# A change to a kernel

A Trainium2 kernel in raw Bass. Each change is traced through the code before it is run; then its result is given, and at the end why.

## The inputs

From the reference program:

~~~python
kernel_name = 'mk_decoder_postln_d1_seqx_r8_7aa371'
~~~

The reference program's inputs, by name, type and shape:

~~~text
x: float32 [2, 256, 256]
ctx_512: float32 [2, 512, 64]
L0_attn_Wq_down: float32 [64, 256]
L0_attn_bq_down: float32 [64]
L0_attn_Wkv_down: float32 [64, 256]
L0_attn_bkv_down: float32 [64]
L0_attn_Wq_up: float32 [128, 64]
L0_attn_bq_up: float32 [128]
L0_attn_Wk_up: float32 [128, 64]
L0_attn_bk_up: float32 [128]
L0_attn_Wv_up: float32 [256, 64]
L0_attn_bv_up: float32 [256]
L0_attn_Wo: float32 [256, 256]
L0_attn_bo: float32 [256]
L0_xattn_Wq: float32 [2048, 256]
L0_xattn_w_kc_q: float32 [16, 128, 192]
L0_xattn_w_kc_kv: float32 [16, 128, 64]
L0_xattn_W_qr: float32 [16, 192, 64]
L0_xattn_W_kr: float32 [16, 64, 64]
L0_xattn_Wo: float32 [256, 2048]
L0_ffn_gate: float32 [8, 256]
L0_ffn_expert_bias: float32 [8]
L0_ffn_w1: float32 [8, 128, 256]
L0_ffn_w2: float32 [8, 256, 128]
L0_ffn_w3: float32 [8, 128, 256]
L0_ffn_shared_w1: float32 [128, 256]
L0_ffn_shared_w2: float32 [256, 128]
L0_ffn_shared_w3: float32 [128, 256]
~~~

## The kernel

This version passes the check below. Parts that the changes do not touch are left out, as marked.

~~~python
from contextlib import ExitStack
import concourse.bass as bass
from concourse import mybir
F32 = mybir.dt.float32
F32R = mybir.dt.float32r
BF16 = mybir.dt.bfloat16
ACT = mybir.ActivationFunctionType
ALU = mybir.AluOpType
AX = mybir.AxisListType
P = 128
D = 256
T = 512
NT = T // P
SEQ = 256
NH = 16
HD = 16
NQUAD = NH // 4
NPAIR = NH // 2
LK = 512
DC = 64
NKC = LK // P
NE = 8
EPS = 1e-5
KROWS = 3 * HD
NUNIT = 2 * NPAIR
NGRP = 2 * NQUAD
ALAG = 2
PK = 776
LATE_STACKS = [(0, 3), (1, 0), (1, 1), (1, 2)]
def product_slots():
    slots = {}
    for p in range(NPAIR):
        fast = p < 4
        i, j = (p // 2, 2 * (p % 2)) if fast else (p - 2, 1)
        for step, q, at in [("E", p + 2, j), ("M", p, j if fast else j + 1), ("G", p + 1, j + 1 if fast else j + 2)]:
            if q < NPAIR:
                slots.setdefault((i, at), []).append((step, q))
    return slots
PRODUCTS = product_slots()
SH = 792
LAG = 2
NQ = 2 * LAG + 1
JOBS = ([(0, -1)] + [(0, e) for e in range(4)] + [(1, -1)] + [(0, e) for e in range(4, NE)]
        + [(1, e) for e in range(NE)])
LAST0 = 9
def decoder_layer(nc, xT_in, pk_in, rope_in, spread_in, wE_in, wcT_in, wq_in, bv_up, xn_in, bo, wop_in, wu_in, sh_in,
                  kv_in, w13_in, w2_in, out):
    stack = ExitStack()
    with stack:
        def sb(name, shape, dt=F32, scope=stack):
            return scope.enter_context(nc.sbuf_tensor(name, shape, dt))
        def sem(name):
            return stack.enter_context(nc.semaphore(name))
# ... lines 54 to 66 left out
        x_nat = sb("x_nat", [P, NT, D])
# ... lines 68 to 73 left out
        KA = sb("KA", [P, 2 * LK], F32R)
        KB = sb("KB", [DC + 4, 2 * LK], F32R)
# ... lines 76 to 99 left out
        CT = sb("CT", [P, NQUAD, T], scope=early)
        CN = sb("CN", [P, NQUAD, T], scope=early)
# ... lines 102 to 113 left out
        QS = sb("QS", [P, NPAIR, T], F32R, scope=early)
        KS = sb("KS", [P, NPAIR, T], F32R, scope=early)
# ... lines 116 to 124 left out
        kv_raw, kvc_sb, kvs_sb = kvp[:, 0:8], kvp[:, 8:12], kvp[:, 12:16]
        late = ExitStack()
        ctxn = sb("ctxn", [P, NPAIR, T], scope=late)
        x2 = sb("x2", [P, NT, D], scope=late)
        x2T = sb("x2T", [P, 2, T], scope=late)
        y = sb("y", [P, NT, D], scope=late)
        xe = sb("xe", [P, 2, NE, 2, SEQ], BF16, scope=late)
        pick = sb("pick", [P, NE, P], F32R, scope=late)
        pick_f = sb("pick_f", [P, NE], scope=late)
        gate_rows = sb("gate_rows", [P, 2, SEQ], F32R, scope=late)
        ghl = sb("ghl", [P, NT, 2 * NE], F32R, scope=late)
        gates = sb("gates", [P, 4, SEQ], scope=late)
        sil = sb("sil", [P, 3, SEQ], scope=late)
        hid = sb("hid", [P, 3, SEQ], BF16, scope=late)
        hsh = sb("hsh", [P, 2, SEQ], scope=late)
        before = sb("before", [P, NE, NE], scope=late)
        gexp = sb("gexp", [P, NT, NE], scope=late)
        gsc = sb("gsc", [P, 4, NT, NE], scope=late)
        cmp = sb("cmp", [P, NT, NE, 2, NE], scope=late)
        w13T = sb("w13T", [P, NE, 2, 2, P], BF16, scope=late)
        w2T = sb("w2T", [P, NE, D], BF16, scope=late)
        sb("behind_moe", [P, 4416 - 3584], scope=late)
        QA = sb("QA", [P, NQ, 2, SEQ], F32R, scope=late)
        QB = sb("QB", [DC + 4, NQ, 2, SEQ], F32R, scope=late)
        xmneg = sb("xmneg", [P, 4, 2, 2], scope=late)
        xmhi = sb("xmhi", [P, 4, 2, 2], F32R, scope=late)
        xmsplit = sb("xmsplit", [P, 4, 2, 2, 2], scope=late)
        psums = sb("psums", [P, 2, 512], scope=late)
        xrcp = sb("xrcp", [P, 2, SEQ], scope=late)
        late.close()
        ps = stack.enter_context(nc.psum_tensor("ps", [P, 8, 512], F32))
        ld_x = sem("ld_x")
        ld_pk = sem("ld_pk")
        ld_rope = sem("ld_rope")
        ld_spread = sem("ld_spread")
        ld_bv = sem("ld_bv")
        ld_bo = sem("ld_bo")
# ... lines 162 to 203 left out
        E_ps = sem("E_ps")
        E_out = sem("E_out")
        G_ps = sem("G_ps")
        G_out = sem("G_out")
        M_ps = sem("M_ps")
        M_out = sem("M_out")
        U_ps = sem("U_ps")
        U_out = sem("U_out")
        kv_rot = sem("kv_rot")
        kvT_ps = sem("kvT_ps")
        kvT_sb = sem("kvT_sb")
        kvT_lo = sem("kvT_lo")
        xbo = sem("xbo")
        proj_ps = [sem(f"proj_ps{k}") for k in range(2)]
        r_sb = [sem(f"r_sb{k}") for k in range(3)]
        st_sb = [sem(f"st_sb{k}") for k in range(3)]
        mv_sb = [sem(f"mv_sb{k}") for k in range(3)]
        ve_sb = [sem(f"ve_sb{k}") for k in range(3)]
        rstd_sb = [sem(f"rstd_sb{k}") for k in range(3)]
        norm_sb = [sem(f"norm_sb{k}") for k in range(3)]
        nT_ps = [sem(f"nT_ps{k}") for k in range(2)]
        nT_sb = [sem(f"nT_sb{k}") for k in range(2)]
        q_ps = sem("q_ps")
        qhi_sb = sem("qhi_sb")
        qlo_sb = sem("qlo_sb")
        qzero = sem("qzero")
        xmax_ps = sem("xmax_ps")
        xmax_sb = sem("xmax_sb")
        xmhi_sb = sem("xmhi_sb")
        xmsplit_sb = sem("xmsplit_sb")
        xmT_ps = sem("xmT_ps")
        xm_sb = sem("xm_sb")
        xexp_ps = sem("xexp_ps")
        xexp_sb = sem("xexp_sb")
        xadd_sb = sem("xadd_sb")
        xlast_sb = sem("xlast_sb")
        xsum_done = sem("xsum_done")
        xpv_done = sem("xpv_done")
# ... lines 242 to 261 left out
        def _(sp):
            sp.dma_start(xT[:], xT_in).then_inc(ld_x, 16)
            sp.dma_start(pk[:], pk_in).then_inc(ld_pk, 16)
            sp.dma_start(spread_f[:], spread_in).then_inc(ld_spread, 16)
            sp.dma_start(rope[:], rope_in).then_inc(ld_rope, 16)
            def product_weights(g):
                pairs, hs = slice(2 * g, 2 * g + 2), slice(4 * g, 4 * g + 4)
                sp.dma_start(wE[:, pairs, :], wE_in[:, pairs, :]).then_inc(ld_wg[g], 16)
                sp.dma_start(wcT[:, hs], wcT_in[:, hs]).then_inc(ld_wg[g], 16)
                sp.dma_start(wq[:, hs, :], wq_in[:, hs, :]).then_inc(ld_wg[g], 16)
            product_weights(0)
            sp.dma_start(bv_row[:], bv_up.rearrange("(a n) -> a n", a=1).broadcast_to([P, D])).then_inc(ld_bv, 16)
            product_weights(1)
            product_weights(2)
            product_weights(3)
            sp.dma_start(x_nat[:], xn_in).then_inc(ld_xn, 16)
            sp.dma_start(bo_row[:], bo.rearrange("(a n) -> a n", a=1).broadcast_to([P, D])).then_inc(ld_bo, 16)
            sp.dma_start(WoPT[:], wop_in).then_inc(ld_wop, 16)
            sp.wait_ge(kv_rot, 10)
            for g in range(4):
                hs = slice(4 * g, 4 * g + 4)
                sp.dma_start(wu[:, hs, :], wu_in[:, hs, :]).then_inc(ld_wu[g], 16)
            sp.dma_start(sh[:], sh_in).then_inc(ld_sh, 16)
            out_rows = out.rearrange("b (u p) d -> p (b u) d", p=P)
            for t in range(NT):
                sp.wait_ge(norm_sb[2], t + 1)
                sp.dma_start(out_rows[:, t, :], y[:, t, :]).then_inc(stored, 16)
            sp.wait_ge(stored, 16 * NT)
        @block.gpsimd
        def _(pool):
            g = nc.gpsimd
            pool.dma_start(kvp[:], kv_in).then_inc(ld_kv, 16)
            g.memset(ident[:], 0.0).then_inc(consts, 1)
            pool.wait_ge(consts, 1)
            g.affine_select(out=ident[:], in_=ident[:], pattern=[[-1, P]], compare_op=ALU.not_equal, fill=1.0,
                            base=0, channel_multiplier=1).then_inc(consts, 1)
# ... lines 298 to 323 left out
            for b in range(2):
                bs = slice(NKC * b, NKC * b + NKC)
                H = DC // 2
# ... lines 327 to 340 left out
            for t in range(NT):
                g.tensor_tensor(x_nat[:, t, :], x_nat[:, t, :], bo_row[:], ALU.add).then_inc(xbo, 1)
            def reciprocal_root(k, t):
                pool.wait_ge(mv_sb[k], t + 1)
                g.tensor_tensor(rstd[:, k, t, 0:1], mv[:, k, t, 1:2], eps_col[:], ALU.add).then_inc(ve_sb[k], 1)
                pool.wait_ge(ve_sb[k], t + 1)
                g.tensor_tensor(rstd[:, k, t, 1:2], rstd[:, k, t, 0:1], mhalf[:], ALU.pow).then_inc(rstd_sb[k], 1)
# ... lines 348 to 352 left out
            def blank_maxima(n):
                pool.wait_ge(q_ps, n + 1)
                g.memset(QB[DC:DC + 4, n % NQ, :, :].bitcast(F32), 0.0).then_inc(qzero, 1)
                pool.wait_ge(qzero, n + 1)
            blank_maxima(0)
# ... lines 358 to 399 left out
            def scaled(k):
                pool.wait_ge(gates_sb, k // 2 + 1)
                e = 4 * (k // 2) + 2 + k % 2
                g.tensor_tensor(xe[:, 1, e], x2T[:, :, SEQ:2 * SEQ], gates[:, k, :].unsqueeze(1).broadcast_to([P, 2, SEQ]),
                                ALU.mult).then_inc(xe_pool, 1)
# ... lines 405 to 410 left out
        def up_bank(q):
            return 4 + q % 3
        def gates_bank(b, v):
            return (7, 6)[v % 2] if b == 0 else (7, 1)[v % 2]
        def xe_ready(b, e):
            if b == 0:
                return xe_dve, e + 1
            k = 2 * (e // 4) + e % 2 + 1
            return (xe_pool, k) if e // 2 % 2 else (xe_dve, NE + k)
        def query_bank(n):
            return 5 if n == 1 else 6
        @block.tensor
        def _(pe):
            def bank(k):
                return ps[:, k, :]
            def keep_busy(count, k):
                for _ in range(count):
                    pe.matmul(ps[:, k, 0:2 * P], busy[:, 0:P], busy[:], start=True, stop=True)
# ... lines 429 to 437 left out
            for swap in range(2):
                for kq in range(2):
                    rows = slice(DC * kq, DC * kq + DC)
                    pe.matmul(bank(4 + 2 * kq + swap), WuT[rows, swap, :], lat[rows, :], start=True, stop=True).then_inc(up_ps, 1)
            def values(t0):
                if t0 == 0:
                    pe.wait_ge(half_sb, 1)
                else:
                    pe.wait_ge(v_sb, 1)
                for k in range(2):
                    t = t0 + k
                    mm = pe.matmul(ps[:, 4, k * D:k * D + D], lat[0:DC, t * P:(t + 1) * P], WvT, start=True, stop=True)
                mm.then_inc(v_ps, 1)
            def stack_tiles(n, qs, first_bank):
                half, kq = n // 2, n % 2
                pe.wait_ge(hi_sb, n + 1)
                pe.wait_ge(lo_sb, n + 1)
                for part, src in enumerate([dhi, dlo]):
                    for k, q in enumerate(qs):
                        rows = slice(32 * q, 32 * q + 32)
                        mm = pe.matmul(bank(first_bank + k), spread[rows, kq, part, :], src[rows, kq, half, :], start=(part == 0),
                                       stop=(part == 1), tile_position=(32 * q, 0))
                mm.then_inc(stack_ps, 1)
# ... lines 461 to 468 left out
            def late_stack(m):
                n, s = 2 + m // 2, m % 2
                if m == 0:
                    pe.wait_ge(stack_act, 2)
                    pe.wait_ge(stack_dve, 2)
                elif s == 0:
                    pe.wait_ge(stack_dve, 2 + m // 2)
                else:
                    pe.wait_ge(stack_act, 3 + m // 2)
                stack_tiles(n, range(2 * s, 2 * s + 2), 2)
# ... lines 479 to 493 left out
            def attn_maxT(i):
                if i == 0:
                    pe.wait_ge(consts, 2)
                pe.wait_ge(mpad_sb, i + 1)
                pe.wait_ge(M_out, 2 if i == 0 else min(NPAIR, i + 3))
                for pr in range(2):
                    for u in range(2):
                        mm = pe.transpose(ps[:, 7, pr * SEQ + u * P:pr * SEQ + (u + 1) * P], mpad[:, i % 2, u, pr, :], ident[:])
                mm.then_inc(mT_ps, 1)
            def attn_exp(i, pr):
                b, g = i // NQUAD, i % NQUAD
                n = 2 * i + pr
                if pr == 0:
                    pe.wait_ge(mT_sb, i + 1)
                if n >= 1:
                    pe.wait_ge(exp_sb, 2 * n)
                for kc in range(2):
                    for par in range(2):
                        r = slice(64 * par, 64 * par + KROWS + 2)
                        mm = pe.matmul(ps[:, 2 + par, kc * SEQ:(kc + 1) * SEQ],
                                       KS[r, 2 * g + pr, b * SEQ + kc * P:b * SEQ + (kc + 1) * P],
                                       QS[r, 2 * g + pr, b * SEQ:(b + 1) * SEQ], start=True, stop=True)
                mm.then_inc(exp_ps, 1)
# ... lines 517 to 530 left out
            def attn_sum(i):
                b, g = i // NQUAD, i % NQUAD
                if i == 0:
                    pe.wait_ge(consts, 7)
                pe.wait_ge(ct_sb, i + 1)
                pe.matmul(ps[:, 4, SEQ:2 * SEQ], sel[:], CT[:, g, b * SEQ:(b + 1) * SEQ], start=True, stop=True).then_inc(sum_ps, 1)
            def attn_proj(t, o, gs):
                pe.wait_ge(cn_sb, NQUAD * (t // 2 + 1))
                if t == 0:
                    pe.wait_ge(ld_wop, 16)
                for g in gs:
                    mm = pe.matmul(o, CN[:, g, t * P:(t + 1) * P], WoPT[:, g, :], start=(g == 0), stop=(g == NQUAD - 1))
                if NQUAD - 1 in gs:
                    mm.then_inc(proj_ps[0], 1)
            def normed_T(k, src, t, bank_no):
                pe.wait_ge(norm_sb[k], t + 1)
                for c in range(2):
                    mm = pe.transpose(ps[:, bank_no, c * P:(c + 1) * P], src[:, t, c * P:(c + 1) * P], ident[:])
                mm.then_inc(nT_ps[k], 1)
            def context_T(b):
                if b == 0:
                    pe.wait_ge(kv_rot, 10)
                    pe.wait_ge(consts, 2)
                    pe.wait_ge(v_sb, 2)
                else:
                    pe.wait_ge(kvT_sb, 2)
                    pe.wait_ge(kvT_lo, 1)
                for j in range(NKC):
                    mm = pe.transpose(ps[:, 4, j * P:(j + 1) * P],
                                      kv_dup[:, NKC * b + j, :, :].rearrange("p s d -> p (s d)"), ident[:])
                mm.then_inc(kvT_ps, 1)
            def step_E(p):
                if p % 2 == 0:
                    pe.wait_ge(ld_wg[p // 2], 48)
                if p == 0:
                    pe.wait_ge(rot_sin, 1)
                if p >= 1:
                    pe.wait_ge(E_out, p)
                for c in range(2):
                    mm = pe.matmul(ps[0:96, 5, c * P:(c + 1) * P], wE[:, p, P + 96 * c:P + 96 * c + 96], wE[:, p, 0:P],
                                   start=True, stop=True)
                mm.then_inc(E_ps, 1)
            def step_G(p):
                pe.wait_ge(E_out, p + 1)
                if p == 0:
                    pe.wait_ge(half_sb, 2)
                if p >= 1:
                    pe.wait_ge(G_out, p)
                for k in range(2):
                    for c in range(2):
                        mm = pe.matmul(ps[:, 6, DC * k:DC * k + DC], wcT[:, 2 * p + k, c, :], E_sb[:, p % 2, c, DC * k:DC * k + DC],
                                       start=(c == 0), stop=(c == 1))
                mm.then_inc(G_ps, 1)
            def step_M(p):
# ... lines 585 to 589 left out
                if p in (2, 4, 5, 6, 7):
                    pe.wait_ge(mT_sb, max(1, p - 2))
                for c in range(2):
                    for k in range(2):
# ... lines 594 to 596 left out
            def step_U(v, o):
                pe.wait_ge(ld_wu[v], 16)
                for p in range(2):
                    for k in range(2):
                        h = 4 * v + 2 * p + k
                        mm = pe.matmul(o[DC * k:DC * k + DC, p * D:(p + 1) * D], wu[:, h, D:D + DC], wu[:, h, 0:D],
                                       start=True, stop=True)
                mm.then_inc(U_ps, 1)
# ... lines 605 to 608 left out
            for i in range(NGRP + 1):
                for j in range(4):
# ... lines 611 to 637 left out
                    if i == 6 and j == 1:
                        pe.wait_ge(E_out, NPAIR)
                        step_U(0, bank(5))
                    if i == 7 and j == 1:
                        pe.wait_ge(U_out, 1)
                        step_U(1, bank(5))
                    if i == 7 and j == 2:
                        pe.wait_ge(G_out, NPAIR)
# ... lines 646 to 649 left out
                    if i == 8 and j < 2:
                        if j == 0:
                            pe.wait_ge(max_sb, 2 * NGRP)
                        step_U(2 + j, bank(j))
                    if i == 8 and j >= 2:
                        normed_T(0, x1, j - 2, 8 - j)
            def query(n):
                b, p = n // NPAIR, n % NPAIR
                if n == 0:
                    pe.wait_ge(nT_sb[0], 2)
                    pe.wait_ge(U_out, NPAIR // 2)
                    pe.wait_ge(M_out, NPAIR)
                if n == NPAIR:
                    pe.wait_ge(nT_sb[0], 4)
                if n >= 2:
                    pe.wait_ge(qlo_sb, 2 * n)
                if n >= 3:
                    pe.wait_ge(xm_sb, 2 * (n - 2))
                for c in range(2):
                    mm = pe.matmul(ps[:, query_bank(n), 0:SEQ], M_sb[:, c, p, :], x1T[:, c, b * SEQ:(b + 1) * SEQ], start=(c == 0), stop=(c == 1))
                mm.then_inc(q_ps, 1)
            def xmax(n, r):
                b = n // NPAIR
                hh, qt = r // 2, r % 2
                u = 4 * n + r
                s = n % NQ
                if r == 0:
                    pe.wait_ge(qzero, n + 1)
                    pe.wait_ge(qhi_sb, 4 * n + 4)
                    pe.wait_ge(qlo_sb, 2 * n + 2)
                if u >= 2:
                    pe.wait_ge(xmax_sb, u - 1)
                q = slice(qt * P, qt * P + P)
                o = bank(u % 2)
                pe.matmul(o, QA[:, s, hh, q], KA[:, b * LK:(b + 1) * LK], start=True, stop=False)
                pe.matmul(o, QB[:, s, hh, q], KB[:, b * LK:(b + 1) * LK],
                          start=False, stop=True).then_inc(xmax_ps, 1)
            def xmaxT(n):
                pe.wait_ge(xmsplit_sb, n + 1)
                pe.wait_ge(qlo_sb, 2 * min(NUNIT, n + 3))
                if n >= 1:
                    pe.wait_ge(xm_sb, 2 * n)
                for qt in range(2):
                    mm = pe.transpose(ps[0:4, 6, qt * P:(qt + 1) * P],
                                      xmsplit[:, n % 4, qt, :, :].rearrange("p h s -> p (h s)"), ident[:])
                mm.then_inc(xmT_ps, 1)
            def xexp(n, kc):
                b = n // NPAIR
                u = NKC * n + kc
                s = n % NQ
                if kc == 0:
                    pe.wait_ge(xm_sb, 2 * n + 2)
                if u == 0:
                    pe.wait_ge(exp_sb, 4 * NGRP)
                if u >= 2:
                    pe.wait_ge(xexp_sb, u - 1)
                k0 = b * LK + kc * P
                o = bank(2 + u % 2)
                pe.matmul(o, KA[:, k0:k0 + P], QA[:, s, :, :], start=True, stop=False)
                pe.matmul(o, KB[:, k0:k0 + P], QB[:, s, :, :], start=False, stop=True).then_inc(xexp_ps, 1)
            def xsum(n):
                if n == NUNIT - 1:
                    pe.wait_ge(xlast_sb, NKC - 1)
                else:
                    pe.wait_ge(xadd_sb, 3 * n + 3)
                for hh in range(2):
                    mm = pe.matmul(ps[DC * hh:DC * hh + DC, 4 + n % 2, SEQ:2 * SEQ], ones64[:],
                                   psums[:, n % 2, hh * SEQ:(hh + 1) * SEQ], start=True, stop=True)
                mm.then_inc(xsum_done, 1)
            def xpv(n, kc):
                b = n // NPAIR
                pe.wait_ge(xexp_sb, NKC * n + kc + 1)
                if kc == 0 and n < 2:
                    pe.wait_ge(sums_sb, NGRP)
                if kc == 0 and n >= 2:
                    pe.wait_ge(ctxn_sb, n - 1)
                for hh in range(2):
                    mm = pe.matmul(ps[DC * hh:DC * hh + DC, 4 + n % 2, 0:SEQ], kv_dup[:, NKC * b + kc, 0, :],
                                   probs[:, n % 2, kc, hh * SEQ:(hh + 1) * SEQ], start=(kc == 0), stop=(kc == NKC - 1))
                if kc == NKC - 1:
                    mm.then_inc(xpv_done, 1)
            def out_proj(t, p):
                o = ps[:, 7, 0:SEQ] if t < 2 else ps[:, t - 2, 0:SEQ]
                pe.wait_ge(ctxn_sb, NPAIR * (t // 2) + p + 1)
                if t == 1 and p == 0:
                    pe.wait_ge(r_sb[1], 1)
                if t >= 2 and p == 0:
                    pe.wait_ge(xmax_sb, 4 * NUNIT)
                    pe.matmul(o, ident[:], x1[:, t, :], start=True, stop=False)
                mm = pe.matmul(o, ctxn[:, p, t * P:(t + 1) * P], U_sb[:, p, :], start=(p == 0 and t < 2), stop=(p == NPAIR - 1))
                if p == NPAIR - 1:
                    mm.then_inc(proj_ps[1], 1)
            def gate_scores(b, o):
                pe.wait_ge(ld_sh, 16)
                pe.wait_ge(nT_sb[1], 2 * b + 2)
                for u in range(2):
                    t = 2 * b + u
                    for c in range(2):
                        mm = pe.matmul(o[:, u * NE:(u + 1) * NE], x2T[:, c, t * P:(t + 1) * P], gateT[:, c, :],
                                       start=(c == 0), stop=(c == 1))
                mm.then_inc(gate_ps, 1)
            def gates_T(b, o):
                pe.wait_ge(route[b], 9)
                for u in range(2):
                    mm = pe.transpose(o[0:2 * NE, u * P:(u + 1) * P], ghl[:, 2 * b + u, :].bitcast(F32), ident[:])
                mm.then_inc(rows_ps, 1)
# ... lines 756 to 775 left out
            def base_rows(b, u):
                pe.matmul(ps[:, 2 + b, u * D:(u + 1) * D], ident[:], x2[:, 2 * b + u, :], start=(u == 0), stop=False,
                          skip_group_check=True)
            def up(q):
# ... lines 780 to 791 left out
                for w in range(2):
                    for c in range(2):
                        if e < 0:
                            lhsT, rhs = sw13T[:, w, c, :], x2T[:, c, b * SEQ:(b + 1) * SEQ]
                        else:
                            lhsT, rhs = w13T[:, e, w, c, :], xe[:, b, e, c, :]
                        mm = pe.matmul(ps[:, up_bank(q), w * SEQ:(w + 1) * SEQ], lhsT, rhs, start=(c == 0), stop=(c == 1))
                mm.then_inc(up_done, 1)
            def down(q):
                b, e = JOBS[q]
                pe.wait_ge(hid_sb, q + 1)
                for u in range(2):
                    o = ps[:, 2 + b, u * D:(u + 1) * D]
                    if e < 0:
                        mm = pe.matmul(o, hsh[:, b, u * P:(u + 1) * P], sw2T, start=False, stop=False,
                                       skip_group_check=True)
                    else:
                        mm = pe.matmul(o, hid[:, q % 3, u * P:(u + 1) * P], w2T[:, e, :], start=False,
                                       stop=(e == NE - 1), skip_group_check=True)
                mm.then_inc(down_done, 1)
            query(0)
            query(1)
            for n in range(NUNIT + LAG):
                for r in range(4):
                    if n == 0 and r % 2 == 0:
                        attn_exp(NGRP - 1, r // 2)
                    if n < 3 and r == 0:
                        attn_sum(NGRP - 3 + n)
                    if n < NUNIT:
                        xmax(n, r)
                    if LAG <= n < NUNIT + LAG:
                        xexp(n - LAG, r)
                    if n < 2 and r == 2:
                        attn_pv(NGRP - 2 + n)
                    if n in (3, 4) and r < 2:
                        if n == 3 and r == 0:
                            pe.wait_ge(mT_sb, NGRP)
                        if n == 4 and r == 0:
                            pe.wait_ge(r_sb[0], 3)
                        attn_proj(n - 1, ps[:, 7, 0:D], (2 * r, 2 * r + 1))
                    if n == 5 and r in (1, 3):
                        if r == 1:
                            pe.wait_ge(r_sb[0], NT)
                        else:
                            pe.wait_ge(nT_sb[0], 3)
                        normed_T(0, x1, 2 + r // 2, 7)
                    if n == NE + 4:
                        out_proj(0, 2 * r)
                        out_proj(0, 2 * r + 1)
                    if n == NE + 5 and r >= 1:
                        for p in range(3 * (r - 1), min(3 * r, NPAIR)):
                            out_proj(1, p)
                    if n == NE + 6 and r == 3:
                        normed_T(1, x2, 0, 7)
                    if n == NE + 7 and r == 1:
                        pe.wait_ge(nT_sb[1], 1)
                        normed_T(1, x2, 1, 7)
                    if n == NE + 7 and r == 3:
                        gate_scores(0, ps[:, 7, 0:SEQ])
                    if n == NUNIT:
                        out_proj(2, r)
                        out_proj(3, r)
                    if n == NUNIT and r == 2:
                        gates_T(0, ps[:, 7, 0:SEQ])
                    if n == NUNIT and r == 3:
                        spread_gates(0, 0)
# ... lines 858 to 915 left out
        def _(act):
# ... lines 917 to 923 left out
            def half_out(kq):
                act.wait_ge(lo_sb, kq + 1)
                a.activation(dense[:, kq, 0, :], ps[:, 4 + 2 * kq, :], ACT.Identity,
                             bias=bias_u[:, 2 * kq:2 * kq + 1]).then_inc(half_sb, 1)
            def stack_out(kq, count, pairs, first_bank):
                act.wait_ge(stack_ps, count)
                src = ps[:, first_bank:first_bank + 2, :]
                if kq == 0:
                    a.activation(KS[:, pairs, :], src, ACT.Identity, bias=one_rows).then_inc(stack_act, 1)
                else:
                    a.activation(QS[:, pairs, :], src, ACT.Copy).then_inc(stack_act, 1)
            def rotated_hi(kq):
                act.wait_ge(rot_sb, kq + 1)
                a.activation(dhi[:, kq, 1, :], dense[:, kq, 1, :], ACT.Copy).then_inc(hi_sb, 1)
# ... lines 938 to 941 left out
            def attn_exp(i, pr):
                n = 2 * i + pr
                act.wait_ge(exp_ps, n + 1)
                if pr == 0 and i >= 2:
                    act.wait_ge(pv_done, i - 1)
                for par in range(2):
                    a.activation(probs[:, i % 2, 2 * pr + par, :], ps[:, 2 + par, :], ACT.Exp, scale=0.25).then_inc(exp_sb, 1)
            def attn_sums_out(i):
                act.wait_ge(sum_ps, i + 1)
                if i >= 1:
                    act.wait_ge(rcp_sb, i)
                a.activation(sums[:], ps[:, 4, SEQ:2 * SEQ], ACT.Copy).then_inc(sums_sb, 1)
            def step_E(p):
                act.wait_ge(E_ps, p + 1)
                if p >= 2:
                    act.wait_ge(G_ps, p - 1)
                a.activation(E_sb[:, p % 2].rearrange("p a b -> p (a b)"), ps[0:96, 5, 0:2 * P], ACT.Copy).then_inc(E_out, 1)
            def step_G(p):
                act.wait_ge(G_ps, p + 1)
                if p >= 2:
                    act.wait_ge(M_ps, p - 1)
                a.activation(G_sb[:, p % 2, :], ps[:, 6, 0:P], ACT.Copy).then_inc(G_out, 1)
            def step_M(p):
                act.wait_ge(M_ps, p + 1)
                a.activation(M_sb[:, :, p, :], ps[:, 7, 0:D].rearrange("p (c m) -> p c m", c=2), ACT.Copy).then_inc(M_out, 1)
            def step_U(v, o):
                act.wait_ge(U_ps, v + 1)
                a.activation(U_sb[:, 2 * v:2 * v + 2, :].rearrange("p a b -> p (a b)"), o, ACT.Copy).then_inc(U_out, 1)
            def context_T(b):
                ks = slice(b * LK, (b + 1) * LK)
                act.wait_ge(kvT_ps, b + 1)
                a.activation(KA[:, ks], ps[:, 4, :], ACT.Copy).then_inc(kvT_sb, 1)
                if b == 0:
                    act.wait_ge(ones_ready, 1)
                act.wait_ge(kvT_sb, 2 * b + 1)
                a.activation(KB[0:DC, ks], KA[0:DC, ks].bitcast(F32), ACT.Copy).then_inc(kvT_sb, 1)
            def attn_ct(i):
                b, g = i // NQUAD, i % NQUAD
                act.wait_ge(pv_done, i + 1)
                a.activation(CT[:, g, b * SEQ:(b + 1) * SEQ], ps[:, 4, 0:SEQ], ACT.Copy).then_inc(ct_sb, 1)
            def normed_T(k, dst, t, bank_no):
                act.wait_ge(nT_ps[k], t + 1)
                a.activation(dst[:, :, t * P:(t + 1) * P], ps[:, bank_no, 0:D].rearrange("p (c q) -> p c q", c=2),
                             ACT.Copy).then_inc(nT_sb[k], 1)
# ... lines 986 to 1019 left out
            def query_hi(n):
                act.wait_ge(q_ps, n + 1)
                for rows in range(2):
                    for hh in range(2):
                        h = slice(DC * hh, DC * hh + DC)
                        o = h if rows == 0 else slice(DC * (1 - hh), DC * (1 - hh) + DC)
                        a.activation(QA[o, n % NQ, hh, :], ps[h, query_bank(n), 0:SEQ], ACT.Copy).then_inc(qhi_sb, 1)
            def xexp(n, kc):
                u = NKC * n + kc
                act.wait_ge(xexp_ps, u + 1)
                if kc == 0 and n >= 2:
                    act.wait_ge(xpv_done, n - 1)
                    act.wait_ge(xadd_sb, 3 * n - 3)
                a.activation(probs[:, n % 2, kc, :], ps[:, 2 + u % 2, :], ACT.Exp).then_inc(xexp_sb, 1)
            def gate_exp(b, o):
                act.wait_ge(gate_ps, b + 1)
                a.activation(gexp[:, 2 * b:2 * b + 2].rearrange("p a b -> p (a b)"), o[:, 0:2 * NE], ACT.Tanh,
                             scale=0.5).then_inc(gexp_sb, 1)
            def gates_T(b, o):
                act.wait_ge(rows_ps, b + 1)
                if b == 0:
                    act.wait_ge(pick_set, 5)
                a.activation(gate_rows[0:2 * NE, b, :], o[0:2 * NE, 0:SEQ], ACT.Copy).then_inc(rows_sb, 1)
            def gates_out(v):
                act.wait_ge(gates_ps, 6 if v == 1 else 7)
                a.activation(gates[:, v - 1:v + 1, :].rearrange("p k q -> p (k q)"), ps[:, gates_bank(1, v), :],
                             ACT.Copy).then_inc(gates_sb, 1)
            def silu(q):
                act.wait_ge(up_done, q + 1)
                if q >= 3:
                    act.wait_ge(hid_sb, q - 2)
                a.activation(sil[:, q % 3, :], ps[:, up_bank(q), 0:SEQ], ACT.Silu).then_inc(sil_sb, 1)
            def maxima_rows(n):
                act.wait_ge(xmT_ps, n + 1)
                for hh in range(2):
                    a.activation(QB[DC:DC + 4, n % NQ, hh, :], ps[0:4, 6, 0:SEQ], ACT.Copy,
                                 scale=own_rows[0:4, hh:hh + 1]).then_inc(xm_sb, 1)
            act.wait_ge(mask_set, 3)
            query_hi(0)
# ... lines 1059 to 1099 left out
        def _(dve):
            v = nc.vector
            v.memset(busy[:], 1.0).then_inc(busy_set, 1)
            v.memset(KB[:].bitcast(F32), 1.0).then_inc(ones_ready, 1)
            dve.wait_ge(ld_pk, 16)
            def half_lo(kq):
                dve.wait_ge(hi_sb, kq + 1)
                v.scalar_tensor_tensor(out=dlo[:, kq, 0, :], in0=ps[:, 4 + 2 * kq, :], scalar=bias_u[:, 2 * kq:2 * kq + 1],
                                       in1=dhi[:, kq, 0, :].bitcast(F32), op0=ALU.add, op1=ALU.subtract).then_inc(lo_sb, 1)
            def sine(kq):
                if kq == 0:
                    dve.wait_ge(ld_rope, 16)
                dve.wait_ge(up_ps, 2 + kq + 1)
                v.scalar_tensor_tensor(out=rtmp[:, kq, 0, :].rearrange("p (b t) -> p b t", b=2),
                                       in0=ps[:, 5 + 2 * kq, :].rearrange("p (b t) -> p b t", b=2),
                                       scalar=bias_u[:, 2 * kq + 1:2 * kq + 2],
                                       in1=rope[:, 1:2, :].broadcast_to([P, 2, SEQ]), op0=ALU.add, op1=ALU.mult).then_inc(rot_sin, 1)
            def rotated_lo(kq):
                dve.wait_ge(hi_sb, 2 + kq + 1)
                v.tensor_tensor(dlo[:, kq, 1, :], dense[:, kq, 1, :], dhi[:, kq, 1, :].bitcast(F32),
                                ALU.subtract).then_inc(lo_sb, 1)
            def stack_out(kq, count, pairs):
                dve.wait_ge(stack_ps, count)
                if kq == 0:
                    v.tensor_scalar(KS[:, pairs, :], ps[:, 2:4, :], one_rows, None, ALU.add).then_inc(stack_dve, 1)
                else:
                    v.tensor_copy(QS[:, pairs, :], ps[:, 2:4, :]).then_inc(stack_dve, 1)
            def values(tt):
                dve.wait_ge(v_ps, tt + 1)
                if tt == 0:
                    dve.wait_ge(ld_bv, 16)
                    dve.wait_ge(v_init, 2)
                for k in range(2):
                    ins = v.tensor_tensor(V1[:, 2 * tt + k, :, 0:HD], ps[:, 4, k * D:(k + 1) * D].rearrange("p (h r) -> p h r", r=HD),
                                          bv_row[:].rearrange("p (h r) -> p h r", r=HD), ALU.add)
                ins.then_inc(v_sb, 1)
# ... lines 1136 to 1141 left out
            def context_lo(b):
                ks = slice(b * LK, (b + 1) * LK)
                dve.wait_ge(kvT_sb, 2 * b + 1)
                v.tensor_tensor(KA[DC:P, ks], ps[DC:P, 4, :], KA[DC:P, ks].bitcast(F32), ALU.subtract).then_inc(kvT_lo, 1)
            def attn_norm(i):
                b, g = i // NQUAD, i % NQUAD
                dve.wait_ge(sums_sb, i + 1)
                if i >= 1:
                    dve.wait_ge(cn_sb, i)
                v.reciprocal(rcp[:], sums[:]).then_inc(rcp_sb, 1)
                dve.wait_ge(rcp_sb, i + 1)
                c = slice(b * SEQ, (b + 1) * SEQ)
                v.tensor_tensor(CN[:, g, c], CT[:, g, c], rcp[:], ALU.mult).then_inc(cn_sb, 1)
            def norm_stats(k, t, src, base):
                if k < 2:
                    dve.wait_ge(proj_ps[k], t + 1)
                else:
                    dve.wait_ge(down_done, LAST0 + 1 if t < 2 else len(JOBS))
                if base is not None:
                    v.tensor_tensor(resid[:, t, :], src, base[:, t, :], ALU.add).then_inc(r_sb[k], 1)
                    dve.wait_ge(r_sb[k], t + 1)
                    src = resid[:, t, :]
                v.bn_stats(stats[:, t, :], src).then_inc(st_sb[k], 1)
                dve.wait_ge(st_sb[k], t + 1)
                v.bn_aggr(mv[:, k, t, :], stats[:, t, :]).then_inc(mv_sb[k], 1)
            def norm_apply(k, t, dst, src=None):
                dve.wait_ge(rstd_sb[k], t + 1)
                v.tensor_scalar(dst[:, t, :], resid[:, t, :] if src is None else src, mv[:, k, t, 0:1], rstd[:, k, t, 1:2], ALU.subtract,
                                ALU.mult).then_inc(norm_sb[k], 1)
            def attn_max(i, pr):
                dve.wait_ge(max_ps, 2 * i + pr + 1)
                if pr == 0 and i >= 2:
                    dve.wait_ge(mpad_sb, i - 1)
                v.tensor_reduce(mneg[:, i % 2, :, 2 * pr:2 * pr + 2].rearrange("p u h -> p h u"),
                                ps[:, 0:2, :].rearrange("p h (u k) -> p h u k", u=2), AX.X, ALU.max,
                                negate=True).then_inc(max_sb, 1)
            def max_split(i):
                dve.wait_ge(max_sb, 2 * i + 2)
                if i == 0:
                    dve.wait_ge(mpad_zero, 1)
                if i >= 2:
                    dve.wait_ge(mT_ps, i - 1)
                v.tensor_copy(mhi[:, i % 2], mneg[:, i % 2]).then_inc(mhi_sb, 1)
                dve.wait_ge(mhi_sb, i + 1)
                at = mpad[:, i % 2].rearrange("p u r (h c) -> p u (r h) c", h=2)
                v.tensor_copy(at[:, :, :, KROWS], mhi[:, i % 2].bitcast(F32))
                v.tensor_tensor(at[:, :, :, KROWS + 1], mneg[:, i % 2], mhi[:, i % 2].bitcast(F32), ALU.subtract).then_inc(mpad_sb, 1)
            def max_rows(i):
                b, g = i // NQUAD, i % NQUAD
                dve.wait_ge(mT_ps, i + 1)
                q = QS[:, 2 * g:2 * g + 2, b * SEQ:(b + 1) * SEQ]
                v.tensor_tensor(q, ps[:, 7, :].rearrange("p (s q) -> p s q", s=2), q.bitcast(F32), ALU.add).then_inc(mT_sb, 1)
            for i in range(NGRP + 1):
                for j in range(4):
# ... lines 1196 to 1203 left out
                    if (i, j) == LATE_STACKS[1]:
                        stack_out(0, 4, slice(6, 8))
                    if (i, j) == LATE_STACKS[3]:
                        stack_out(1, 6, slice(6, 8))
                    if i < NGRP and j == 2:
                        max_split(i)
# ... lines 1210 to 1213 left out
                    if i == NGRP - 1 and j >= 2:
                        if j == 2:
                            dve.wait_ge(xbo, NT)
                        norm_stats(0, j - 2, ps[:, 8 - j, 0:D], x_nat)
                    if i == NGRP and j >= 2:
                        norm_apply(0, j - 2, x1)
            def query_lo(n):
                for hh in range(2):
                    dve.wait_ge(qhi_sb, 4 * n + 4)
                    h = slice(DC * hh, DC * hh + DC)
                    v.tensor_tensor(QB[0:DC, n % NQ, hh, :], ps[h, query_bank(n), 0:SEQ], QA[h, n % NQ, hh, :].bitcast(F32),
                                    ALU.subtract).then_inc(qlo_sb, 1)
            def xmax(n, r):
                u = 4 * n + r
                hh, qt = r // 2, r % 2
                dve.wait_ge(xmax_ps, u + 1)
                v.tensor_reduce(xmneg[:, n % 4, qt, hh:hh + 1], ps[:, u % 2, :], AX.X, ALU.max,
                                negate=True).then_inc(xmax_sb, 1)
            def xmax_split(n):
                dve.wait_ge(xmax_sb, 4 * n + 4)
                if n >= 4:
                    dve.wait_ge(xmT_ps, n - 3)
                v.tensor_copy(xmhi[:, n % 4], xmneg[:, n % 4]).then_inc(xmhi_sb, 1)
                dve.wait_ge(xmhi_sb, n + 1)
                v.tensor_copy(xmsplit[:, n % 4, :, :, 0], xmhi[:, n % 4].bitcast(F32))
                v.tensor_tensor(xmsplit[:, n % 4, :, :, 1], xmneg[:, n % 4], xmhi[:, n % 4].bitcast(F32),
                                ALU.subtract).then_inc(xmsplit_sb, 1)
            def xrecip(n):
                dve.wait_ge(xsum_done, n + 1)
                dve.wait_ge(xpv_done, n + 1)
                if n >= 2:
                    dve.wait_ge(ctxn_sb, n - 1)
                v.reciprocal(xrcp[:, n % 2, :], ps[:, 4 + n % 2, SEQ:2 * SEQ]).then_inc(xrcp_sb, 1)
            def xnorm(n):
                b, p = n // NPAIR, n % NPAIR
                dve.wait_ge(xrcp_sb, n + 1)
                v.tensor_tensor(ctxn[:, p, b * SEQ:(b + 1) * SEQ], ps[:, 4 + n % 2, 0:SEQ], xrcp[:, n % 2, :],
                                ALU.mult).then_inc(ctxn_sb, 1)
            def routing(b):
                ts = slice(2 * b, 2 * b + 2)
                dve.wait_ge(gexp_sb, b + 1)
                if b == 0:
# ... lines 1256 to 1268 left out
                dve.wait_ge(route[b], 5)
                v.tensor_reduce(gsc[:, 0, ts], cmp[:, ts].rearrange("p t e s j -> p t e (s j)"), AX.X, ALU.add).then_inc(route[b], 1)
                dve.wait_ge(route[b], 6)
                v.scalar_tensor_tensor(out=gsc[:, 3, ts], in0=gsc[:, 0, ts], scalar=1.5, in1=gsc[:, 1, ts], op0=ALU.is_lt,
# ... lines 1273 to 1277 left out
            def scaled(b, e):
                k = e % 2
                dve.wait_ge(gates_ps, (1, 2, 3, 4, 5, 6, 8)[4 * b + e // 2])
                v.tensor_tensor(xe[:, b, e], x2T[:, :, b * SEQ:(b + 1) * SEQ],
                                ps[:, gates_bank(b, e // 2), k * SEQ:(k + 1) * SEQ].unsqueeze(1).broadcast_to([P, 2, SEQ]),
                                ALU.mult).then_inc(xe_dve, 1)
            query_lo(0)
            query_lo(1)
            for n in range(NUNIT + LAG + 2):
                if n == NPAIR + LAG + 3:
                    norm_stats(1, 0, ps[:, 7, 0:SEQ], x1)
                if n == NPAIR + LAG + 6:
                    routing(0)
                if n < NUNIT:
                    xmax(n, 0)
                if n == NPAIR + LAG + 4:
                    norm_apply(1, 0, x2)
                    norm_stats(1, 1, ps[:, 7, 0:SEQ], x1)
                if n == NPAIR + LAG + 5:
                    norm_apply(1, 1, x2)
                if n in (4, 5):
                    norm_apply(0, n - 2, x1)
                if n < NUNIT:
                    xmax(n, 1)
                if n < NUNIT:
                    xmax(n, 2)
                if n < 3:
                    attn_norm(NGRP - 3 + n)
                if n < NUNIT:
                    xmax(n, 3)
                    xmax_split(n)
                if n in (3, 4):
                    norm_stats(0, n - 1, ps[:, 7, 0:D], x_nat)
                if n >= LAG + 2:
                    xrecip(n - LAG - 2)
                    xnorm(n - LAG - 2)
                if n + 2 < NUNIT:
                    query_lo(n + 2)
                if NUNIT <= n < NUNIT + 2:
                    scaled(0, 2 * (n - NUNIT))
                    scaled(0, 2 * (n - NUNIT) + 1)
                if n == NUNIT + 1:
                    for kc in range(1, NKC):
                        dve.wait_ge(xexp_sb, NKC * (NUNIT - 1) + kc + 1)
                        if kc == 1:
                            dve.wait_ge(xsum_done, NUNIT - 2)
                        else:
                            dve.wait_ge(xlast_sb, kc - 1)
                        s = (NUNIT - 1) % 2
                        v.tensor_tensor(psums[:, s, :], probs[:, s, 0, :] if kc == 1 else psums[:, s, :], probs[:, s, kc, :],
                                        ALU.add).then_inc(xlast_sb, 1)
            def hidden(q):
                dve.wait_ge(sil_sb, q + 1)
                b, e = JOBS[q]
                dst = hsh[:, b, :] if e < 0 else hid[:, q % 3, :]
                if q >= 3:
                    dve.wait_ge(down_done, q - 2)
                v.tensor_tensor(dst, sil[:, q % 3, :], ps[:, up_bank(q), SEQ:2 * SEQ], ALU.mult).then_inc(hid_sb, 1)
# ... lines 1336 to 1338 left out
            for t in (2, 3):
                norm_stats(1, t, ps[:, t - 2, 0:D], None)
            scaled(0, 6)
            scaled(0, 7)
# ... lines 1343 to 1369 left out
def rotary_tables():
# ... lines 1371 to 1375 left out
    rope_c = np.tile(cos.T, (4, 1))
    rope_s = np.concatenate([np.tile(-sin.T, (2, 1)), np.tile(sin.T, (2, 1))], 0)
# ... lines 1378 to 1383 left out
def spread_table():
    import numpy as np
    blocks = [[(0, 1), (2,)], [(0, 2), (1,)]]
    out = np.zeros((4, 32, 2, 2, P), np.float32)
    for kq in range(2):
        for part in range(2):
            for block in blocks[kq][part]:
                for par in range(2):
                    for r in range(HD):
                        out[:, HD * par + r, kq, part, 64 * par + HD * block + r] = 1.0
    return out.reshape(P, 4 * P)
# ... lines 1395 to 1436 left out
def kernel(**inputs):
# ... lines 1438 to 1442 left out
    for name, a in laid_out(inputs).items():
        a = np.ascontiguousarray(a)
        arrays[f"in_{name}"] = a
        args.append(nc.dram_tensor(f"in_{name}", a.shape, mybir.dt.from_np(a.dtype), kind="ExternalInput").ap())
    args.append(nc.dram_tensor("out_0", (2, SEQ, D), F32, kind="ExternalOutput").ap())
# ... lines 1448 to 1451 left out
~~~

## The check

Each version is built for the chip and then run in the instruction-level simulator with its race detector on. The run must end, and the outputs must be finite and agree with the reference within bounds. A version can fail by a data race, a semaphore race, a deadlock, NaN or inf, wrong values, a read of memory that it has not written, or a refusal by the build. The simulator fills memory that was never written with NaN and refuses most reads of bytes that still belong to an earlier tile.

## Change 1, to the kernel above

~~~diff
--- before.py
+++ after.py
@@ -146,6 +146,8 @@
         sb("behind_moe", [P, 4416 - 3584], scope=late)
         QA = sb("QA", [P, NQ, 2, SEQ], F32R, scope=late)
         QB = sb("QB", [DC + 4, NQ, 2, SEQ], F32R, scope=late)
+        QU = sb("QU", [P, 3, SEQ], F32R, scope=late)
+        KU = sb("KU", [P, 2 * LK], F32R, scope=late)
         xmneg = sb("xmneg", [P, 4, 2, 2], scope=late)
         xmhi = sb("xmhi", [P, 4, 2, 2], F32R, scope=late)
         xmsplit = sb("xmsplit", [P, 4, 2, 2, 2], scope=late)
@@ -213,6 +215,7 @@
         kvT_ps = sem("kvT_ps")
         kvT_sb = sem("kvT_sb")
         kvT_lo = sem("kvT_lo")
+        kv_up = sem("kv_up")
         xbo = sem("xbo")
         proj_ps = [sem(f"proj_ps{k}") for k in range(2)]
         r_sb = [sem(f"r_sb{k}") for k in range(3)]
@@ -226,6 +229,7 @@
         q_ps = sem("q_ps")
         qhi_sb = sem("qhi_sb")
         qlo_sb = sem("qlo_sb")
+        qup = [sem(f"qup{k}") for k in range(2)]
         qzero = sem("qzero")
         xmax_ps = sem("xmax_ps")
         xmax_sb = sem("xmax_sb")
@@ -282,6 +286,15 @@
                 hs = slice(4 * g, 4 * g + 4)
                 sp.dma_start(wu[:, hs, :], wu_in[:, hs, :]).then_inc(ld_wu[g], 16)
             sp.dma_start(sh[:], sh_in).then_inc(ld_sh, 16)
+            for b in range(2):
+                ks = slice(b * LK, (b + 1) * LK)
+                sp.wait_ge(qhi_sb, 4)
+                sp.dma_start(KU[DC:P, ks].bitcast(F32), KA[0:DC, ks].bitcast(F32)).then_inc(kv_up, 16)
+            for n in range(2, NUNIT):
+                sp.wait_ge(qlo_sb, 2 * n + 2)
+                if n >= 5:
+                    sp.wait_ge(xmax_ps, 2 * (n - 3) + 2)
+                sp.dma_start(QU[DC:P, n % 3, :].bitcast(F32), QB[0:DC, n % NQ, 1, :].bitcast(F32)).then_inc(qup[n % 2], 16)
             out_rows = out.rearrange("b (u p) d -> p (b u) d", p=P)
             for t in range(NT):
                 sp.wait_ge(norm_sb[2], t + 1)
@@ -668,22 +681,29 @@
                 for c in range(2):
                     mm = pe.matmul(ps[:, query_bank(n), 0:SEQ], M_sb[:, c, p, :], x1T[:, c, b * SEQ:(b + 1) * SEQ], start=(c == 0), stop=(c == 1))
                 mm.then_inc(q_ps, 1)
-            def xmax(n, r):
-                b = n // NPAIR
-                hh, qt = r // 2, r % 2
-                u = 4 * n + r
-                s = n % NQ
-                if r == 0:
+            def xmax(n, qt):
+                b, s = n // NPAIR, n % NQ
+                u = 2 * n + qt
+                if qt == 0:
                     pe.wait_ge(qzero, n + 1)
                     pe.wait_ge(qhi_sb, 4 * n + 4)
                     pe.wait_ge(qlo_sb, 2 * n + 2)
-                if u >= 2:
-                    pe.wait_ge(xmax_sb, u - 1)
+                    if n == 2:
+                        pe.wait_ge(kv_up, 32)
+                    if n >= 2:
+                        pe.wait_ge(qup[n % 2], 16 * (n // 2))
+                if u >= 1:
+                    pe.wait_ge(xmax_sb, u)
                 q = slice(qt * P, qt * P + P)
-                o = bank(u % 2)
-                pe.matmul(o, QA[:, s, hh, q], KA[:, b * LK:(b + 1) * LK], start=True, stop=False)
-                pe.matmul(o, QB[:, s, hh, q], KB[:, b * LK:(b + 1) * LK],
-                          start=False, stop=True).then_inc(xmax_ps, 1)
+                ks = slice(b * LK, (b + 1) * LK)
+                for hh in range(2):
+                    pe.matmul(bank(hh), QA[:, s, hh, q], KA[:, ks], start=True, stop=False)
+                pe.matmul(bank(0), QB[0:DC, s, 0, q], KB[0:DC, ks], start=False, stop=True)
+                if n < 2:
+                    mm = pe.matmul(bank(1), QB[0:DC, s, 1, q], KB[0:DC, ks], start=False, stop=True)
+                else:
+                    mm = pe.matmul(bank(1), QU[DC:P, n % 3, q], KU[DC:P, ks], start=False, stop=True)
+                mm.then_inc(xmax_ps, 1)
             def xmaxT(n):
                 pe.wait_ge(xmsplit_sb, n + 1)
                 pe.wait_ge(qlo_sb, 2 * min(NUNIT, n + 3))
@@ -734,7 +754,7 @@
                 if t == 1 and p == 0:
                     pe.wait_ge(r_sb[1], 1)
                 if t >= 2 and p == 0:
-                    pe.wait_ge(xmax_sb, 4 * NUNIT)
+                    pe.wait_ge(xmax_sb, 2 * NUNIT)
                     pe.matmul(o, ident[:], x1[:, t, :], start=True, stop=False)
                 mm = pe.matmul(o, ctxn[:, p, t * P:(t + 1) * P], U_sb[:, p, :], start=(p == 0 and t < 2), stop=(p == NPAIR - 1))
                 if p == NPAIR - 1:
@@ -817,8 +837,8 @@
                         attn_exp(NGRP - 1, r // 2)
                     if n < 3 and r == 0:
                         attn_sum(NGRP - 3 + n)
-                    if n < NUNIT:
-                        xmax(n, r)
+                    if n < NUNIT and r % 2 == 0:
+                        xmax(n, r // 2)
                     if LAG <= n < NUNIT + LAG:
                         xexp(n - LAG, r)
                     if n < 2 and r == 2:
@@ -1223,14 +1243,11 @@
                     h = slice(DC * hh, DC * hh + DC)
                     v.tensor_tensor(QB[0:DC, n % NQ, hh, :], ps[h, query_bank(n), 0:SEQ], QA[h, n % NQ, hh, :].bitcast(F32),
                                     ALU.subtract).then_inc(qlo_sb, 1)
-            def xmax(n, r):
-                u = 4 * n + r
-                hh, qt = r // 2, r % 2
-                dve.wait_ge(xmax_ps, u + 1)
-                v.tensor_reduce(xmneg[:, n % 4, qt, hh:hh + 1], ps[:, u % 2, :], AX.X, ALU.max,
-                                negate=True).then_inc(xmax_sb, 1)
+            def xmax(n, qt):
+                dve.wait_ge(xmax_ps, 2 * n + qt + 1)
+                v.tensor_reduce(xmneg[:, n % 4, qt, :], ps[:, 0:2, :], AX.X, ALU.max, negate=True).then_inc(xmax_sb, 1)
             def xmax_split(n):
-                dve.wait_ge(xmax_sb, 4 * n + 4)
+                dve.wait_ge(xmax_sb, 2 * n + 2)
                 if n >= 4:
                     dve.wait_ge(xmT_ps, n - 3)
                 v.tensor_copy(xmhi[:, n % 4], xmneg[:, n % 4]).then_inc(xmhi_sb, 1)
@@ -1297,20 +1314,16 @@
                     norm_apply(1, 1, x2)
                 if n in (4, 5):
                     norm_apply(0, n - 2, x1)
-                if n < NUNIT:
-                    xmax(n, 1)
-                if n < NUNIT:
-                    xmax(n, 2)
                 if n < 3:
                     attn_norm(NGRP - 3 + n)
-                if n < NUNIT:
-                    xmax(n, 3)
-                    xmax_split(n)
-                if n in (3, 4):
-                    norm_stats(0, n - 1, ps[:, 7, 0:D], x_nat)
                 if n >= LAG + 2:
                     xrecip(n - LAG - 2)
                     xnorm(n - LAG - 2)
+                if n in (3, 4):
+                    norm_stats(0, n - 1, ps[:, 7, 0:D], x_nat)
+                if n < NUNIT:
+                    xmax(n, 1)
+                    xmax_split(n)
                 if n + 2 < NUNIT:
                     query_lo(n + 2)
                 if NUNIT <= n < NUNIT + 2:
~~~

### Trace

1. Hunks in order.
- New SBUF tensors `QU` [128,3,256] and `KU` [128,1024], F32R, scope `late`, between `QB` and `xmneg`.
- New semaphores `kv_up`, `qup[0..1]`.
- SP: two DMAs `KA[0:DC]` → `KU[DC:P]` after `qhi_sb>=4`; for n=2..15 a DMA `QB[0:DC, n%5, 1]` → `QU[DC:P, n%3]`.
- PE `xmax(n, qt)`: both heads per call, banks 0 and 1, one `xmax_ps` increment, new waits.
- `out_proj`: `xmax_sb` target 64 → 32.
- PE loop: `xmax` at r=0,2 only.
- DVE `xmax`: one reduce over `ps[:, 0:2, :]`; `xmax_split` waits 2n+2.
- DVE loop: two `xmax` calls gone; `xrecip/xnorm` and `norm_stats(0)` moved before `xmax(n,1)`.

2. Counts. `xmax_ps` and `xmax_sb` each reach 2·16=32, matching `out_proj`. PE call u waits `xmax_sb>=u`, so all earlier reduces have left banks 0 and 1 before the overwrite. DVE waits `2n+qt+1`, raised by the last matmul. The Trainium skill, "TensorE: Matmul & The Clock Gate", states that matmuls start and end in program order, so that increment covers all four. The output `xmneg[:, n%4, qt, :]` is [128,2] against an input [128,2,512]; shapes agree.

3. Is `KA` written before the `KU` DMAs read it? `qhi_sb>=4` needs `query_hi(0)`, which needs `query(0)`, which waits `nT_sb[0]>=2`. ScalarE raises that in the early phase. In `context_T(b)` ScalarE writes `KA[:, ks]` and then waits `kvT_sb>=2b+1` on its own write. The calls of `context_T` are left out; the function is defined before lines 986 to 1019, and `query_hi` is defined after them. If both calls sit there, the order holds through ScalarE's own wait. `context_lo` writes `KA[DC:P]` only, disjoint from the rows read. `kv_up>=32` is the full count of both DMAs, so either arrival order means both landed.

4. `qup` counts. n=2 waits `qup[0]>=16`, n=3 `qup[1]>=16`, n=4 `qup[0]>=32`, n=15 `qup[1]>=112`, seven DMAs (3,5,…,15). Can DMA n+2 fill the count of DMA n? DMA 4 waits `qlo_sb>=10`, from `query_lo(4)`. DVE issues it in trip 2 after `xmax(2,1)`, whose wait on `xmax_ps>=6` follows PE's wait `qup[0]>=16`. One DMA is in flight per semaphore, and each increment follows the previous wait.

5. Slot reuse. `QU` slot n%3 was last read by `xmax(n-3,1)`, done at `xmax_ps = 2(n-3)+2`; for n=5 that is 6, the SP wait. The source `QB[0:DC, n%5, 1]` is written under `qlo_sb>=2n+2`. It is rewritten by `query_lo(n+5)` in trip n+3, after `xmax(n+3,1)` and so after PE's wait on DMA n. The memset and `maxima_rows` touch rows 64..67 only.

6. Arithmetic. Head 1 was QA·KA plus QB[0:68]·KB[0:68], with rows 64..67 zeroed by `blank_maxima`. Now only rows 0..63 enter. `KB[0:DC]` is a copy of `KA[0:DC]`, which is also what `KU[DC:P]` holds, so the sums are unchanged. Both operands start at partition 64, and the two row tiles write different banks (0 and 1). Consecutive full-height and half-height matmuls into one bank form an accumulation with `start` on the first only.

7. Are the DMA operands legal? Both sides are bitcast to F32, so no cast is requested on the SP queue. The matmul then reads F32R bytes last written as F32. Whether the build demands an F32R-typed writer, the Trainium skill does not say. The printed kernel writes matmul operands through F32 views too (`KB[:].bitcast(F32)` memset, `QB` memset), though by engines, not DMA. The copied values are already rounded. A refusal stays possible but is not shown.

8. Address reuse. `late` tensors are allocated in the space of `early` tensors, and the pad `behind_moe` of 4416−3584 words places `QA` onward over chosen early bytes. `QU` is 3·256·4 = 3072 bytes and `KU` 1024·4 = 4096 bytes per partition. `KU` begins where `QB` ended plus 3072, and `xmneg` … `xrcp` move up by 7168 bytes. Offsets of `late`, in words: ctxn 4096, x2 1024, x2T 1024, y 1024, xe 4096, pick 1024, pick_f 8, gate_rows 512, ghl 64, gates 1024, sil 768, hid 384, hsh 512, before 64, gexp 32, gsc 128, cmp 512, w13T 2048, w2T 1024, pad 832: 20200. `QA` and `QB` add 2560 each, so `QU` starts near 25320, `KU` near 26088, `xmneg` near 27112, and the end moves from about 26920 to 28712. The early list is mostly left out, so the tensors beneath cannot be named. `CT` and `CN` come early in that list, `QS` and `KS` (4096 words each) late, with nine lines after them.

9. When do the new writers run against early accesses? The `KU` DMAs follow only `query_hi(0)`. At that time PE still has `attn_exp(7, 0..1)` to run in trip 0, reading `KS` and `QS` pairs 6,7, columns 256..511. DVE `max_rows(7)` writes the same `QS` part. If `QA` lies over `QS` pairs already finished, the bytes after `QB` lie over the later part of `KS` or the tensors behind it. The wait `qhi_sb>=4` in place of `kvT_sb` indicates that the DMA was delayed until early readers of those bytes are done. `QU` is first written at n=2, after `query_lo(2)`, itself behind `query(2)`, which DVE consumes at the end of trip 0; heads n<2 avoid `QU` for that reason. The old 1600-word tail was written from trip 0 on (`xmneg`) and the region was safe from there; `KU` covers its last 830 words or so and 190 beyond, slightly earlier. No printed line shows an overlap with a live tensor, and none excludes one.

10. Deadlock in the reordered DVE loop? Trip n: `xrecip(n-4)` waits `xsum_done`, `xpv_done >= n-3` before `xmax(n,1)`. PE `xmax(n,1)` needs only `xmax(n,0)` reduced, done first. PE `xmax(n+1,0)` needs DVE `xmax(n,1)` and `query_lo(n+1)` from trip n−1. So `xsum(n-4)`, `xpv(n-4)` must be issued by PE within trip n; these calls are in the lines left out. `xexp(n-4)` runs in trip n−2, and the passing order already put `xrecip(n-4)` before `query_lo(n+2)`; a PE call as late as trip n+1 is unlikely. `norm_stats(0,2)` in trip 3 needs `attn_proj` at r=0,1 of PE trip 3, which precede `xmax(3,1)`. No cycle appears. SP: `ld_sh` is issued before the new waits, and the stores come after DMA 15. `query(n+2)` placement is unseen; SP waits only on counts that precede PE's `qup` wait.

11. Removed waits: only the old `xmax_ps` and `xmax_sb` waits, replaced by the stricter ones of step 2. The `xmneg` slot n%4 is rewritten four trips after `xmax_split`, with DVE self-waits such as `xmhi_sb` between.

12. Weighing. Counts, slots, banks and arithmetic close on printed lines. Open points are the overlap of `KU` and the shifted tail with early tensors (a race), then a build refusal of DMA-written F32R operands. Neither is shown. The riskiest new access is the `KU` DMA, ordered by `sp.wait_ge(qhi_sb, 4)` and consumed under `pe.wait_ge(kv_up, 32)`. The forecast is a pass, with a race the likeliest alternative.

Verdict before the run: it passes the check (chance of passing: 57 in 100).

### Result

The version failed with a data race.

~~~text
PsumBankConflict: PSUM bank conflict (core 0): PE WRITE(ps) and the earlier DVE READ(ps) both use PSUM bank 7, partitions 0-31, and nothing orders them: the earlier instruction is DVE instruction #226 and engine PE is only synchronized with DVE instructions through #225.
Prior Instruction I-3275 : DVE TensorTensor wait:S[proj_ps1]>=2 out=[dt.float32@resid_set+256:[[1024, 128], [1, 256]]] in=[dt.float32@ps_set+3584:[[4096, 128], [1, 256]], dt.float32@x1_set+256:[[1024, 128], [1, 256]]] op=AluOpType.add  update:S[r_sb1]++1
Current Instruction I-1829 :  PE Matmult wait:S[norm_sb1]>=1 out=[dt.float32@ps_set+3584:[[4096, 128], [1, 128]]] in=[dt.float32@ident_set:[[128, 128], [1, 128]], dt.float32@x2_set:[[1024, 128], [1, 128]]] start_tensor_calc=True stop_tensor_calc=True is_transpose=True tile_size=(128, 128) tile_position=(0, 0) 
~~~

## Trying a fix

The PE transpose of `normed_T(1, x2, 0, 7)`, waiting only `norm_sb[1]>=1`, writes bank 7 while the add of DVE `norm_stats(1, 1, ...)` (#226, raising `r_sb[1]` to 2) may still read `out_proj(1)` there. In DVE trip 14 the order is `xmax(14, 0)`, `norm_apply(1, 0, x2)`, that add, then `xmax(14, 1)`. Before the change, PE `xmax(14, 3)` waited `xmax_sb>=58`, which the old `xmax(14, 1)` raises after the add. The new PE `xmax(14, 1)` has u=29 and waits `xmax_sb>=29`, raised by `xmax(14, 0)` before it. So the rewritten PE `xmax` lost a borrowed order. The repair here supplies `r_sb[1]>=2` before the transpose; moving the DVE add would only borrow an order again. The other printed bank 7 handovers carry waits of their own.

~~~diff
--- before.py
+++ after.py
@@ -863,4 +863,5 @@
                             out_proj(1, p)
                     if n == NE + 6 and r == 3:
+                        pe.wait_ge(r_sb[1], 2)
                         normed_T(1, x2, 0, 7)
                     if n == NE + 7 and r == 1:
~~~

The wait orders the transpose after the DVE add that reads bank 7. It cannot deadlock: that add needs `proj_ps[1]>=2`, which PE raises in trip 13, and `r_sb[1]` reaches 2 because only t=0 and t=1 pass a base. No count or space changes. The run got as far as trip 14, which speaks for the earlier waits and the `KU` placement. A similar borrowed order in left-out lines, mostly in the expert part, remains the risk. Chance of passing: 85 in 100.

The patched version passed the check.

The run confirms the fault and the cure on the simulator, though the patched version was not run on a chip. The added `pe.wait_ge(r_sb[1], 2)` orders exactly the reader that was left uncovered and keeps the whole change. One sentence is false: "The other printed bank 7 handovers carry waits of their own." `out_proj(0)` has none for ScalarE's last `normed_T(0)` read; `query(NPAIR)` supplies it with `nT_sb[0]>=4`.

## Why change 1 failed

The rule comes from the Trainium skill, "PSUM — Partial Sum Buffer": two engines must be ordered by semaphore per bank and quadrant. Before the change, the four-reduce `xmax` chain carried that order into PE's last slot of the trip. A chip would be harmed if the two accesses overlap (not run): that page gives status 1004 and wrong reads, and the transpose overwrites projection columns that the add still needs.

The trace in hindsight. Step 11 went wrong: "Removed waits: only the old `xmax_ps` and `xmax_sb` waits, replaced by the stricter ones of step 2." The new waits are stricter for banks 0 and 1, but not for bank 7 in trip 14. The step assumed that the old `xmax_sb` waits guarded nothing else. Step 10 walked the reordered DVE loop for deadlock only, and no step visited bank 7. Running trip 14 on both printed loops would have shown the fault. Step 12's claim that banks close on printed lines was therefore false.

The counts of steps 2, 4, 5 and 8 hold on a recount. Step 9's claim that the old tail "was safe from there" was unsupported. The 832 old tail words under `KU` were the last 320 of `psums` and all of `xrcp`. DVE first writes `xrcp` in trip 4, and the early writes of `psums` are in left-out lines; of the tail, the printed lines show only the small `xmneg` group written in trip 0.

The two open points, `KU` over early tensors and DMA-written F32R operands, stand unchanged in the patched version. The failing version had already been built and run, so the feared build refusal did not come, and the race detector reported no overlap race in the patched version.

To carry over. When a change removes or moves cross-engine waits inside an interleaved loop, find how far into the other engine's program each old and new wait reaches. Then recheck every PSUM bank and every SBUF buffer that one engine reuses after the old wait and that the other engine may still be using at the point the new wait reaches, in that trip or a later one, including lines that the diff does not touch. Each such reuse needs a wait of its own or another wait that still orders it.
